# A change to a kernel

A Trainium2 kernel in raw Bass. Each change is traced through the code before it is run; then its result is given, and at the end why.

## The inputs

The reference program's inputs, by name, type and shape:

~~~text
x: float32 [1, 2048, 256]
ctx_1024: float32 [1, 1601, 256]
L0_attn_w_qkv: float32 [768, 256]
L0_attn_w_out: float32 [256, 256]
L0_attn_b_out: float32 [256]
L0_xattn_w_cq: float32 [256]
L0_xattn_b_cq: float32 []
L0_xattn_w_c: float32 [256]
L0_xattn_b_c: float32 []
L0_xattn_w_q: float32 [256]
L0_xattn_b_q: float32 []
L0_xattn_W_l: float32 [256, 1024]
L0_xattn_b_l: float32 [256]
L0_ffn_Wm: float32 [256, 256]
L0_ffn_bm: float32 [256]
L0_ffn_expert_emb: float32 [32, 16]
L0_ffn_W1: float32 [16, 32, 128]
L0_ffn_b1: float32 [16, 128]
L0_ffn_W2: float32 [16, 128, 32]
L0_ffn_b2: float32 [16, 32]
L0_ffn_Wo: float32 [256, 256]
L0_ffn_bo: float32 [256]
~~~

## The kernel

This version passes the check below. Parts that the changes do not touch are left out, as marked.

~~~python
from contextlib import ExitStack
import concourse.bass as bass
from concourse import mybir
F32 = mybir.dt.float32
F32R = mybir.dt.float32r
BF16 = mybir.dt.bfloat16
ALU = mybir.AluOpType
ACT = mybir.ActivationFunctionType
AX = mybir.AxisListType
P = 128
T = 2048
D = 256
KD = D // P
NB = T // P
CH = 512
NC = T // CH
BPC = CH // P
# ... lines 18 to 31 left out
FH, FD = 8, 32
NE, EI = 16, 128
EG = 4
NEG = NE // EG
# ... lines 36 to 39 left out
def at(i, n=1):
# ... lines 41 to 47 left out
class Chain:
# ... lines 49 to 53 left out
    def wait(self):
        self.eng.wait_ge(self.sem, self.base + self.n)
    def link(self, instruction):
        self.then(instruction)
        self.wait()
# ... lines 59 to 72 left out
class LayerNorm:
    def __init__(self, ph, name):
        self.stats, self.mv = ph.sb(name + "_stats", [P, NB, 6]), ph.sb(name + "_mv", [P, NB, 2])
        self.var, self.std, self.rstd = (ph.sb(f"{name}_{n}", [P, NB]) for n in ("var", "std", "rstd"))
        self.collected, self.var_ready, self.std_ready, self.rstd_ready, self.done = (
            ph.sem(f"{name}_{n}") for n in ("collected", "var_ready", "std_ready", "rstd_ready", "done"))
    def collect(self, dve, x, c):
# ... lines 80 to 87 left out
        dve.tensor_scalar(self.var[:, at_c], self.mv[:, at_c, 1], LN_EPS, None, ALU.add).then_inc(self.var_ready, 1)
# ... lines 89 to 92 left out
    def apply(self, dve, x, out, c):
        at_c = slice(c * BPC, (c + 1) * BPC)
        dve.wait_ge(self.std_ready, c + 1)
        dve.reciprocal(self.rstd[:, at_c], self.std[:, at_c]).then_inc(self.rstd_ready, 1)
        dve.wait_ge(self.rstd_ready, c + 1)
        for b in range(c * BPC, (c + 1) * BPC):
            dve.tensor_scalar(out[:, b, :], x[:, b, :], self.mv[:, b, 0:1], self.rstd[:, b:b + 1],
                              ALU.subtract, ALU.mult).then_inc(self.done, 1)
class Turn:
# ... lines 102 to 115 left out
    def high(self, act, hi, c, k, plain=None):
        n = c * KD + k
        act.wait_ge(self.turned, n + 1)
        if plain is not None:
            act.activation(plain, self.banks[n % 2], ACT.Copy)
        act.activation(hi, self.banks[n % 2], ACT.Copy).then_inc(self.high_done, 1)
    def low(self, dve, hi, lo, c, k):
        n = c * KD + k
        dve.wait_ge(self.high_done, n + 1)
        dve.tensor_tensor(lo, self.banks[n % 2], hi, ALU.subtract).then_inc(self.low_done, 1)
def phase_qkv(nc, io, keep):
    with Phase(nc, "qkv") as ph:
        x = ph.sb("x", [P, NB, D])
# ... lines 129 to 161 left out
        def _(dve):
# ... lines 163 to 166 left out
            def triple(n):
                dve.wait_ge(p1_ready, n + 1)
                dve.tensor_tensor(rem[:, n % 3, :], banks[:, QB + n % 3, :], parts[:, n % 3, 0, :], ALU.subtract)\
                    .then_inc(r1_ready, 1)
            def finish(n):
                dve.wait_ge(p2_ready, n + 1)
                dve.tensor_tensor(parts[:, n % 3, 2, :], rem[:, n % 3, :], parts[:, n % 3, 1, :], ALU.subtract)\
# ... lines 174 to 181 left out
            dve.tensor_tensor(wl[:, :, :], w[:, :, :], wh[:, :, :], ALU.subtract).then_inc(w_split, 1)
# ... lines 183 to 193 left out
            for b in range(1, NB, 2):
# ... lines 195 to 197 left out
        def _(act):
            def first(n):
# ... lines 200 to 202 left out
                act.activation(parts[:, n % 3, 0, :], banks[:, QB + n % 3, :], ACT.Copy).then_inc(p1_ready, 1)
            def second(n):
                act.wait_ge(r1_ready, n + 1)
                act.activation(parts[:, n % 3, 1, :], rem[:, n % 3, :], ACT.Copy).then_inc(p2_ready, 1)
# ... lines 207 to 213 left out
            act.activation(wh[:, :, :], w[:, :, :], ACT.Copy).then_inc(wh_done, 1)
# ... lines 215 to 217 left out
            for c in range(NC):
                for n in range(c * FT, (c + 1) * FT):
                    first(n)
                    if n >= 1:
                        second(n - 1)
                if c + 2 < NC:
                    high(c + 2)
            second(NQ - 1)
            for b in range(0, NB, 2):
                act.wait_ge(v_ready, b + 1)
                act.activation(keep["v"][:, b, :], banks[:, VB + b % 3, 0:D], ACT.Copy).then_inc(v_out_act, 1)
        @block.tensor
        def _(pe):
# ... lines 231 to 248 left out
            for b in range(NB):
# ... lines 250 to 256 left out
def max_tiles():
    return [(qb, c, min(CH, (qb + 1) * P - c * CH), h)
            for qb in range(NB) for c in range(qb // BPC + 1) for h in range(HG)]
def ring_items(steps, tiles, ahead, lag):
    ns, wait = len(steps), 6
    chunk_end = {max(u for u, tile in enumerate(tiles) if tile[0] // BPC == qc): qc for qc in range(NC)}
    def with_rows(run):
        items, pending = [], []
        for n, (a, u) in enumerate(run):
            items.append(("max", a, u))
            if u in chunk_end:
                pending.append((n + wait, ("rows", a, chunk_end[u])))
# ... lines 269 to 272 left out
    before = with_rows([(0, u) for u in range(ahead)])
    items = with_rows([(0, u) for u in range(ahead, len(tiles))] + [(1, u) for u in range(ahead)])
    cost = lambda item: 64 + tiles[item[2]][2] if item[0] == "max" else 300
    weights = [(CH - off + 64) * w for _, _, off in steps for w in (2, 1, 1)]
    plan, given, due, total = [[[], [], [], []] for _ in range(ns + lag)], 0.0, 0.0, sum(map(cost, items))
    for slot, weight in enumerate(weights):
        due += total * weight / sum(weights)
        while items and (given + cost(items[0]) / 2 <= due or slot == len(weights) - 1):
# ... lines 281 to 286 left out
def phase_attention(nc, io, keep):
    with Phase(nc, "att") as ph:
        qst, kst = ph.sb("qst", [P, NH * T], BF16), ph.sb("kst", [P, NH * T], BF16)
        vg = ph.sb("vg", [P, NB, HG, 32])
# ... lines 291 to 293 left out
        pmax = ph.sb("pmax", [P, HG * NB, NC])
# ... lines 295 to 303 left out
        S, O, RING = 0, 4, (5, 6, 7)
# ... lines 305 to 315 left out
        AHEAD = next(u for u, tile in enumerate(tiles) if tile[0] == NB - 5)
        before, plan = ring_items(steps, tiles, AHEAD, LAG)
        last_plan = [[[item for item in slot if not item[1]] for slot in step] for step in plan]
        flat = lambda p: [item for step in p for slot in step for item in slot]
        FIRST, ITEMS = len(before), len(flat(plan))
# ... lines 321 to 324 left out
        def rows_at(g, qc):
            if ("rows", 0, qc) in before:
                return before.index(("rows", 0, qc)) if g == 0 else FIRST + (g - 1) * ITEMS + flat(plan).index(("rows", 1, qc))
            return FIRST + g * ITEMS + flat(plan if g < NG - 1 else last_plan).index(("rows", 0, qc))
# ... lines 329 to 447 left out
        def _(act):
# ... lines 449 to 461 left out
            def copy_output(g, qc):
                act.wait_ge(pv_done, FREE + g * NS + last_step[qc] + 1)
                act.activation(osb[:, qc % 2, :], banks[:, O, :], ACT.Copy).then_inc(o_copied, 1)
# ... lines 465 to 468 left out
        def _(dve):
            def max_tile(r, u, bank):
                qb, c, width, h = tiles[u]
                n = h * NB + qb
# ... lines 473 to 475 left out
            def split_maxima(r, qc, reduced):
# ... lines 477 to 479 left out
                chain.link(dve.tensor_reduce(nmax[:, :, :], own, AX.X, ALU.max, negate=True))
                chain.link(dve.tensor_copy(npart[:, 0, :, :], nmax[:, :, :]))
                chain.link(dve.tensor_tensor(nrem[:, :, :], nmax[:, :, :], npart[:, 0, :, :], ALU.subtract))
                chain.link(dve.tensor_copy(npart[:, 1, :, :], nrem[:, :, :]))
                assert chain.n == CHAIN
                dve.tensor_tensor(npart[:, 2, :, :], nrem[:, :, :], npart[:, 1, :, :], ALU.subtract).then_inc(nm_split, 1)
# ... lines 486 to 494 left out
            def scale_output(g, qc, bank, n):
                dve.wait_ge(ring_read, FIRST + g * ITEMS + n)
                turned = banks[:, bank, :].rearrange("p (b h d) -> p b h d", b=BPC, h=HG)
                dve.reciprocal(rden[:, :, :], turned[:, :, :, HD]).then_inc(rden_ready, 1)
                dve.wait_ge(rden_ready, g * NC + qc + 1)
                return dve.tensor_tensor(keep["attn"][:, qc * BPC:(qc + 1) * BPC, at(g * (HG * HD), HG * HD)]
                                         .rearrange("p b (h d) -> p b h d", h=HG), turned[:, :, :, 0:HD],
                                         rden[:, :, :].unsqueeze(3).broadcast_to([P, BPC, HG, HD]), ALU.mult)
# ... lines 503 to 537 left out
def phase_projection(nc, io, keep):
    x1, cn, cT, ch, cl = (keep[n] for n in ("x1", "cn", "cT", "ch", "cl"))
    with Phase(nc, "proj") as ph:
# ... lines 541 to 569 left out
        def _(pool):
            pool.wait_ge(bias_in, 16)
            for b in range(NB):
                if b % BPC == 0:
                    pool.wait_ge(x_in[b // BPC], 16)
                pool.tensor_tensor(x1[:, b, :], x1[:, b, :], bias[:, :], ALU.add).then_inc(xb_done, 1)
            pool.wait_ge(ctx_high, 1)
            pool.tensor_tensor(keep["qTl"][:, :, :], qT, keep["qTh"][:, :, :], ALU.subtract).then_inc(ctx_low, 1)
            pool.wait_ge(ctx_high, 2)
            pool.tensor_tensor(keep["ql"][:, :, :], q, keep["qh"][:, :, :], ALU.subtract).then_inc(ctx_low, 1)
        @block.vector
        def _(dve):
# ... lines 582 to 584 left out
            dve.tensor_tensor(wl[:, :, :], w[:, :, :], wh[:, :, :], ALU.subtract).then_inc(w_split, 1)
# ... lines 586 to 593 left out
            for c in range(NC):
                for b in range(c * BPC, (c + 1) * BPC):
                    dve.wait_ge(o_ready, b + 1)
                    dve.wait_ge(xb_done, b + 1)
                    dve.tensor_tensor(x1[:, b, :], banks[:, 4 + b % 2, 0:D], x1[:, b, :], ALU.add).then_inc(o_added, 1)
# ... lines 599 to 607 left out
        def _(act):
# ... lines 609 to 618 left out
            for c in range(NC):
# ... lines 620 to 624 left out
                if c == 0:
                    act.wait_ge(qT_in, 16)
                    act.activation(keep["qTh"][:, :, :], qT, ACT.Copy).then_inc(ctx_high, 1)
                if c == NC - 1:
                    act.wait_ge(q_in, 16)
                    act.activation(keep["qh"][:, :, :], q, ACT.Copy).then_inc(ctx_high, 1)
# ... lines 631 to 658 left out
def phase_cross(nc, io, keep):
    cT = keep["cT"]
    with Phase(nc, "cross") as ph:
# ... lines 662 to 666 left out
        prob, total, rtotal = ph.sb("prob", [P, L]), ph.sb("total", [P, NB]), ph.sb("rtotal", [P, NB])
        pTh, pTl = ph.sb("pTh", [P, LB, P], F32R), ph.sb("pTl", [P, LB, P], F32R)
        banks = ph.ps("banks", [P, 8, CH])
        S, R, O = 0, 4, 6
        GROUPS = [list(range(t, min(t + 4, LB))) for t in range(0, LB, 4)]
# ... lines 672 to 689 left out
        def _(pool):
            pool.wait_ge(b_in, 16)
            for b in range(NB):
                pool.tensor_tensor(keep["x1"][:, b, :], keep["x1"][:, b, :], keep["bias_f"][:, :], ALU.add).then_inc(xb_done, 1)
# ... lines 694 to 696 left out
            pool.tensor_tensor(wl[:, KD:3 * KD, :], w[:, KD:3 * KD, :], wh[:, KD:3 * KD, :], ALU.subtract).then_inc(split_done, 1)
            pool.wait_ge(xb_done, NB)
            pool.wait_ge(split_done, 1)
        @block.vector
        def _(dve):
            def weigh(i, first=False):
                for k in range(KD):
                    dve.tensor_scalar(cw[:, k, :], cT[:, k, at(i * P, P)], wcol[:, 0, k:k + 1], wcol[:, 1, k:k + 1],
                                      ALU.mult, ALU.add).then_inc(cw_s, 1)
# ... lines 706 to 708 left out
                dve.tensor_tensor(cwl[:, :, :], cw[:, :, :], cwh[:, :, :], ALU.subtract).then_inc(cw_ready, 1)
            def context_term(i):
                if not isinstance(i, int):
                    dve.wait_ge(dots, 2 * i)
                dve.tensor_tensor(junk[:, :], keep["cn"][:, at(i), :].rearrange("p a d -> p (a d)"), wc[:, :],
                                  ALU.mult).then_inc(dots, 1)
                dve.wait_ge(dots, 2 * i + 1)
                dve.tensor_reduce(keep["rowc"][:, at(i)], junk[:, :], AX.X, ALU.add).then_inc(dots, 1)
# ... lines 717 to 720 left out
            def low(i):
                for g, ts in enumerate(GROUPS):
                    dve.wait_ge(high_done, i * NGR + g + 1)
                    r = rows(ts[-1])
                    dve.tensor_tensor(pTl[0:r, ts[0]:ts[-1] + 1, :], banks[0:r, R + g % 2, 0:len(ts) * P]
                                      .rearrange("p (t c) -> p t c", c=P), pTh[0:r, ts[0]:ts[-1] + 1, :],
                                      ALU.subtract).then_inc(low_done, 1)
            def normalise(i):
                dve.reciprocal(rtotal[:, at(i)], total[:, at(i)]).then_inc(r_ready, 1)
                dve.wait_ge(r_ready, i + 1)
                dve.wait_ge(o_ready, i + 1)
                dve.tensor_scalar(keep["c2q"][:, at(i), :].rearrange("p a d -> p (a d)"), banks[:, O, 0:D],
                                  rtotal[:, at(i)], None, ALU.mult).then_inc(o_done, 1)
# ... lines 734 to 739 left out
            with dve.Fori(1, NB - 1) as i:
# ... lines 741 to 745 left out
            low(NB - 2)
            maximum(NB - 1)
            normalise(NB - 2)
            dve.wait_ge(dots, 2 * (NB - 1))
            context_term(NB - 1)
            low(NB - 1)
            normalise(NB - 1)
        @block.scalar
        def _(act):
# ... lines 755 to 758 left out
            def high(i):
                for g, ts in enumerate(GROUPS):
                    act.wait_ge(turned, i * NGR + g + 1)
                    r = rows(ts[-1])
                    act.activation(pTh[0:r, ts[0]:ts[-1] + 1, :], banks[0:r, R + g % 2, 0:len(ts) * P]
                                   .rearrange("p (t c) -> p t c", c=P), ACT.Copy).then_inc(high_done, 1)
            exponent(0)
            with act.Fori(1, NB) as i:
                high(i - 1)
                exponent(i)
            high(NB - 1)
        @block.tensor
        def _(pe):
            CHUNKS = [(a, min(a + CH, LPAD)) for a in range(0, LPAD, CH)]
            def score(i, chunk, first=False):
                a, b = CHUNKS[chunk]
                if chunk == 0:
                    pe.wait_ge(cw_ready, i + 1)
                    if not first:
# ... lines 778 to 782 left out
            def turn(i, g, first=False):
# ... lines 784 to 796 left out
            for chunk in range(4):
                score(0, chunk, first=True)
            pe.wait_ge(in_, 32)
            with pe.Fori(1, NB) as i:
# ... lines 801 to 809 left out
            for g in range(NGR):
                turn(NB - 1, g)
            attend(NB - 1)
def phase_fuse(nc, io, keep):
    x1, cn, cT, ch, cl, c2q = (keep[n] for n in ("x1", "cn", "cT", "ch", "cl", "c2q"))
    with Phase(nc, "fuse") as ph:
        ident, ones, w, wh, wl, bs, rowc = (keep[n] for n in ("ident", "ones", "wf", "wfh", "wfl", "bs", "rowc"))
        e = ph.sb("e", [P, NB, 32])
        smax = ph.sb("smax", [P, NB])
        wm, gate = ph.sb("wm", [P, KD, D]), ph.sb("gate", [P, FH * NE // 2])
        one = ph.sb("one", [P, 8])
# ... lines 821 to 839 left out
        def _(pool):
# ... lines 841 to 844 left out
            pool.tensor_tensor(keep["wml"][:, :, :], wm[:, :, :], keep["wmh"][:, :, :], ALU.subtract).then_inc(route_split, 1)
            pool.tensor_tensor(keep["gl"][:, :], gate[:, :], keep["gh"][:, :], ALU.subtract).then_inc(route_split, 1)
            for n in range(NC * KD):
# ... lines 848 to 851 left out
                pool.tensor_tensor(ml[:, c % 2, k, :], mul[:, k, :], mh[:, c % 2, k, :], ALU.subtract).then_inc(ml_done, 1)
            pool.wait_ge(route_split, 4)
        @block.vector
        def _(dve):
            chain = Chain(dve, chain_s)
            dve.memset(e[:, :, :], 0.0).then_inc(e_zero, 1)
            def softmax_over_tokens():
                chain.link(dve.tensor_tensor(smax[:, :], rowc[:, :], keep["nmax"][:, :], ALU.subtract))
                for n in range(3):
                    chain.link(dve.tensor_scalar(smax[:, :], smax[:, :], bs[:, n:n + 1], None, ALU.add))
# ... lines 862 to 866 left out
            def fuse_weights():
                dve.wait_ge(sm_pe, 3)
                chain.link(dve.reciprocal(one[:, 4:5], banks[:, SM, P + 2:P + 3]))
                dve.wait_ge(sm_pe, 4)
                dve.tensor_scalar(q2c[:, :], banks[:, SM + 1, 0:D], one[:, 4:5], None, ALU.mult).then_inc(sm, 1)
                dve.wait_ge(sm_pe, 5)
                chain.link(dve.tensor_copy(q2col[:, :], banks[:, SM, 256:256 + KD]))
                for k in range(KD):
                    chain.then(dve.scalar_tensor_tensor(out=w[:, k, :], in0=w[:, 3 * KD + k, :], scalar=q2col[:, k:k + 1],
                                                        in1=w[:, k, :], op0=ALU.mult, op1=ALU.add))
                chain.wait()
                chain.link(dve.tensor_copy(wh[:, 0:KD, :], w[:, 0:KD, :]))
                dve.tensor_tensor(wl[:, 0:KD, :], w[:, 0:KD, :], wh[:, 0:KD, :], ALU.subtract).then_inc(w_fused, 1)
            def low_q(c, k):
# ... lines 881 to 884 left out
                dve.tensor_tensor(mul[:, k, :], turn_q.banks[n % 2], cT[:, k, tokens(c)], ALU.mult).then_inc(mul_done, 1)
# ... lines 886 to 893 left out
            for c in range(NC):
                for b in range(c * BPC, (c + 1) * BPC):
                    dve.wait_ge(z_ready, b + 1)
                    dve.tensor_tensor(x1[:, b, :], banks[:, 4 + b % 2, 0:D], x1[:, b, :], ALU.add).then_inc(z_added, 1)
# ... lines 898 to 906 left out
        def _(act):
            def high_q(c):
# ... lines 909 to 912 left out
                for k in range(KD):
                    act.wait_ge(mul_done, c * KD + k + 1)
                    act.activation(mh[:, c % 2, k, :], mul[:, k, :], ACT.Copy).then_inc(mh_done, 1)
            def high_n(c):
                for k in range(KD):
                    turn_n.high(act, keep["nh"][:, k, tokens(c)], c, k)
            act.wait_ge(sm, 3)
            act.wait_ge(e_zero, 1)
            act.activation(e[:, :, 0], smax[:, :], ACT.Exp, bias=one[:, 2:3], accum_out=one[:, 3:4]).then_inc(sm_e, 1)
            high_q(0)
            for c in range(NC):
                if c + 1 < NC:
                    high_q(c + 1)
                ln.root(act, c)
                if c >= 1:
                    high_n(c - 1)
            high_n(NC - 1)
        @block.tensor
        def _(pe):
            def softmax_over_tokens():
                pe.wait_ge(sm, 1)
                pe.transpose(banks[0:1, SM, 0:P], one[:, 0:1], ident[:, :]).then_inc(sm_pe, 1)
                pe.wait_ge(sm, 2)
                pe.matmul(banks[:, SM, P:P + 1], ones[0:1, :], one[0:1, 1:2], start=True, stop=True).then_inc(sm_pe, 1)
                pe.wait_ge(sm_e, 1)
                pe.matmul(banks[:, SM, P + 2:P + 3], ones[:, :], one[:, 3:4], start=True, stop=True).then_inc(sm_pe, 1)
                for b in range(NB):
                    j = b % 4
                    last = pe.matmul(banks[32 * j:32 * j + 32, SM + 1, 0:D], e[:, b, :], cn[:, b, :], start=b < 4, stop=b >= NB - 4)
                last.then_inc(sm_pe, 1)
                pe.wait_ge(sm, 4)
                for k in range(KD):
                    last = pe.matmul(banks[:, SM, 256 + k:257 + k], q2c[:, k * P:(k + 1) * P], ones[:, 0:1],
                                     start=True, stop=True)
                last.then_inc(sm_pe, 1)
            def turn_attended(c):
                for k in range(KD):
                    turn_q.turn(pe, c2q, c, k)
            def turn_norm(c):
                for k in range(KD):
                    turn_n.turn(pe, cn, c, k, ready=ln.done)
            def fuse(c):
                pe.wait_ge(ml_done, (c + 1) * KD)
                pe.wait_ge(turn_q.low_done, (c + 1) * KD)
                if c == 0:
                    pe.wait_ge(w_fused, 1)
                for b in range(c * BPC, (c + 1) * BPC):
                    if b >= 2:
                        pe.wait_ge(z_added, b - 1)
                    tok, own = slice(b * P, (b + 1) * P), slice((b % BPC) * P, (b % BPC + 1) * P)
                    terms = [(qTh[:, c % 2, k, own], qTl[:, c % 2, k, own], wh[:, KD + k, :], wl[:, KD + k, :])
                              for k in range(KD)]
                    terms += [(mh[:, c % 2, k, own], ml[:, c % 2, k, own], wh[:, 2 * KD + k, :], wl[:, 2 * KD + k, :])
                              for k in range(KD)]
                    terms += [(ch[:, k, tok], cl[:, k, tok], wh[:, k, :], wl[:, k, :]) for k in range(KD)]
                    split_product(pe, banks[:, 4 + b % 2, 0:D], terms).then_inc(z_ready, 1)
            turn_attended(0)
            softmax_over_tokens()
            for c in range(NC):
                if c + 1 < NC:
                    turn_attended(c + 1)
                fuse(c)
                if c >= 1:
                    turn_norm(c - 1)
            turn_norm(NC - 1)
def phase_route(nc, io, keep):
    nh, nl, stack, wT = (keep[n] for n in ("nh", "nl", "stack", "wT"))
    with Phase(nc, "route") as ph:
        identb = ph.sb("identb", [P, P], BF16)
        wh, wl, gh, gl, bcol, iota = (keep[n] for n in ("wmh", "wml", "gh", "gl", "bcol", "iota"))
        HE = FH * NE
        th, tl = ph.sb("th", [P, 2, KD, CH], F32R), ph.sb("tl", [P, 2, KD, CH], F32R)
        G = BPC * FH
        row = {n: ph.sb(n, [P, G, NE]) for n in ("wgt", "rem")}
        rows = keep["attn"][:, :, :].rearrange("p b d -> p (b d)").rearrange("p (n g e) -> p n g e", g=G, e=NE)
        row.update((n, rows[:, i, :, :]) for i, n in enumerate(("shifted", "expd", "eq", "cand", "first", "rest", "second", "chosen")))
        col = {n: ph.sb(n, [P, G]) for n in ("max", "sum", "rsum", "top", "pick")}
        free = keep["v"][:, :, :].rearrange("p b d -> p (b d)")
        w1f = free[0:96, 0:NE * EI]
        wof = free[:, NE * EI:NE * EI + KD * D].rearrange("p (k d) -> p k d", k=KD)
# ... lines 993 to 1001 stand in the diff
        HB = BPC // 2
        def half(a, x):
            return a[:, x * (G // 2):(x + 1) * (G // 2)]
        def wide(name, x):
            return half(row[name], x).rearrange("p (b q h) e -> p b q (h e)", b=HB, q=FH // 2)
        def part(x, n):
            return parts[:, x * HB:(x + 1) * HB, :, n, :]
        block = ph.stack.enter_context(nc.Block())
        @block.sync
        def _(sp):
            for dst, name in ((w1f, "w1"), (keep["b1"][:, :], "b1"), (keep["b2"][:, :], "b2"), (keep["sum_w"][:, :], "sum_w"),
                              (keep["w2"][:, :, :], "w2")):
                sp.dma_start(dst, io[name]).then_inc(ffn_in, 16)
            sp.dma_start(keep["bias"][:, :], io["bo"].partition_broadcast(P)).then_inc(ffn_in, 16)
            sp.dma_start(wof, io["wo"].rearrange("(k p) f -> p k f", p=P)).then_inc(ffn_in, 16)
            for c in range(NC):
                sp.wait_ge(th_done, (c + 1) * KD)
                sp.wait_ge(tl_done, (c + 1) * KD)
                for rows, src in enumerate((th, tl, th)):
                    for h in range(4):
                        sp.dma_start(stack[rows * FD:(rows + 1) * FD, c * KD:(c + 1) * KD, h, :].bitcast(F32),
                                     src[h * FD:(h + 1) * FD, c % 2, :, :].bitcast(F32)).then_inc(stacked[c % 2], 16)
            for s in stacked:
                sp.wait_ge(s, 12 * 16 * NC // 2)
            sp.wait_ge(ffn_in, 112)
        @block.gpsimd
# ... lines 1028 to 1046 stand in the diff
                    if c >= 1:
                        pool.wait_ge(p2_done, 2 * c + x - 1)
                        pool.wait_ge(p3_done, 2 * c + x - 1)
                    pool.tensor_tensor(wide("rem", x), wide("wgt", x), part(x, 0), ALU.subtract).then_inc(rem_done, 1)
# ... lines 1051 to 1069 stand in the diff
            pool.wait_ge(x_added, NB)
        @block.vector
        def _(dve):
            chains = (Chain(dve, chain0), Chain(dve, chain1))
            indices = iota[:, :].unsqueeze(1).broadcast_to([P, G // 2, NE])
            spread = lambda name, x: half(col[name], x).unsqueeze(2).broadcast_to([P, G // 2, NE])
            def link(do):
                for x, chain in enumerate(chains):
                    if chain.n:
                        chain.wait()
                    chain.then(do(x))
            def largest(out, of):
                link(lambda x: dve.tensor_reduce(half(col[out], x), half(row[of], x), AX.X, ALU.max))
            def pick_first(out):
                largest("pick", "cand")
                link(lambda x: dve.tensor_tensor(half(row[out], x), half(row["cand"], x), spread("pick", x), ALU.is_equal))
            def pair(n):
                dve.wait_ge(th_done, n + 1)
                c, k = n // KD, n % KD
                dve.scalar_tensor_tensor(out=tl[:, c % 2, k, :], in0=banks[:, X + n % 2, :], scalar=bcol[:, k:k + 1],
                                         in1=th[:, c % 2, k, :], op0=ALU.add, op1=ALU.subtract).then_inc(tl_done, 1)
            for k in range(KD):
                pair(k)
            for c in range(NC):
                gates = banks[:, GB + c % 2, :].rearrange("p (g e) -> p g e", e=NE)
                dve.wait_ge(g_ready, c + 1)
                link(lambda x: dve.tensor_reduce(half(col["max"], x), half(gates, x), AX.X, ALU.max))
                for x in range(2):
                    chains[x].wait()
                    dve.tensor_tensor(half(row["shifted"], x), half(gates, x), spread("max", x), ALU.subtract).then_inc(shifted, 1)
# ... lines 1100 to 1107 stand in the diff
                largest("top", "rest")
                if c + 1 < NC:
                    for k in range(KD):
# ... lines 1111 to 1127 stand in the diff
                act.wait_ge(h_ready, n + 1)
                c, k = n // KD, n % KD
                if c >= 2:
                    act.wait_ge(stacked[c % 2], 12 * 16 * (c // 2))
                    act.wait_ge(g_ready, c - 1)
                act.activation(th[:, c % 2, k, :], banks[:, X + n % 2, :], ACT.Identity,
                               bias=bcol[:, k:k + 1]).then_inc(th_done, 1)
            for k in range(KD):
                high(k)
# ... lines 1137 to 1148 stand in the diff
                        act.wait_ge(turned, c)
                    act.activation(part(x, 0), wide("wgt", x), ACT.Copy).then_inc(p1_done, 1)
                for x in range(2):
                    act.wait_ge(rem_done, 2 * c + x + 1)
                    act.activation(part(x, 1), wide("rem", x), ACT.Copy).then_inc(p2_done, 1)
                act.wait_ge(turned, c + 1)
                for q in range(FH // 2):
                    src = banks[0:96, TB + q // 2, :].bitcast(BF16)[:, (q % 2) * CH:(q % 2 + 1) * CH]
                    act.activation(wT[:, c * 2 + q // 2, q % 2, :], src, ACT.Copy).then_inc(copied, 1)
        @block.tensor
        def _(pe):
            def product(c):
                for k in range(KD):
                    n = c * KD + k
                    if n >= 2:
                        pe.wait_ge(tl_done, n - 1)
                    feat = slice(k * P, (k + 1) * P)
                    split_product(pe, banks[:, X + n % 2, :], [(wh[:, j, feat], wl[:, j, feat], nh[:, j, tokens(c)],
                                                                nl[:, j, tokens(c)]) for j in range(KD)]).then_inc(h_ready, 1)
            def gate(c):
                pe.wait_ge(tl_done, (c + 1) * KD)
                for b in range(BPC):
                    for k in range(KD):
                        tok, at_ = slice(b * P, (b + 1) * P), b * P + k * (HE // 2)
                        last = split_product(pe, banks[:, GB + c % 2, at_:at_ + HE // 2],
                                             [(th[:, c % 2, k, tok], tl[:, c % 2, k, tok], gh[:, :], gl[:, :])])
                last.then_inc(g_ready, 1)
            def turn(c):
                pe.wait_ge(p3_done, 2 * c + 2)
                if c >= 1:
                    pe.wait_ge(copied, c * (FH // 2))
                else:
                    pe.wait_ge(identb_in, 32)
                for q in range(FH // 2):
                    dst = banks[0:96, TB + q // 2, :].bitcast(BF16)
                    for b in range(BPC):
                        last = pe.transpose(dst[:, (q % 2) * CH + b * P:(q % 2) * CH + (b + 1) * P],
                                            parts[:, b, q, :, :].rearrange("p a e -> p (a e)"), identb[:, :])
                last.then_inc(turned, 1)
            product(0)
            gate(0)
            product(1)
            for c in range(NC):
                if c + 1 < NC:
                    gate(c + 1)
                if c + 2 < NC:
                    product(c + 2)
                turn(c)
def phase_experts(nc, io, keep):
    nh, nl, stack, wT, x2 = (keep[n] for n in ("nh", "nl", "stack", "wT", "x1"))
    acc = keep["v"][:, 0:8, :].rearrange("p (q h c) d -> p q h (c d)", q=2, h=2)
    prod = keep["v"][:, 8:16, :].rearrange("p (q h c) d -> p q h (c d)", q=2, h=2)
    hid0 = keep["attn"][:, :, :].rearrange("p (e h c) d -> p e h (c d)", e=EG, h=2)
    high, low = (a[:, :, :].rearrange("p k t -> p (k t)") for a in (nh, nl))
    R = KD * NC
    NST = 2 * NEG
    NX = NST * EG
    with Phase(nc, "ffn") as ph:
        w1, w2, b1, b2, spread_w, sum_w, woh, wol, bias = (keep[n] for n in (
            "w1", "w2", "b1", "b2", "spread_w", "sum_w", "woh", "wol", "bias"))
        hid1 = ph.sb("hid1", [P, EG, 2, CH])
        hid = (hid0, hid1)
        wide = ph.sb("wide", [P, 2, 2, CH])
        banks = ph.ps("banks", [P, 8, CH])
        combined = ph.sb("combined", [P, CH])
        A, B, W = 0, 6, 7
        a_ready, gelu_done, b_ready, wide_ready, wide_copied, prod_ready, \
            added, sum_ready, comb_out, comb_high, comb_low, out_ready, out_added, stored = map(ph.sem, (
                "a_ready", "gelu_done", "b_ready", "wide_ready",
                "wide_copied", "prod_ready", "added", "sum_ready", "comb_out", "comb_high", "comb_low", "out_ready",
                "out_added", "stored"))
        block = ph.stack.enter_context(nc.Block())
        NHALF = 2 * NST
        COMBINE = (13, 5)
        def back(r, j, by):
            return (r, j - by) if j >= by else (r - 1, j - by + NHALF)
        def pair_of(x):
            return x % 3
        def earlier_tiles(x):
            last = x - 3 if x >= 3 else max(y for y in range(NX) if pair_of(y) == x) - NX
# ... lines 1229 to 1240 left out
        def _(pool):
            def add(r, n):
# ... lines 1243 to 1246 left out
                pool.tensor_tensor(acc[:, q, :, :], acc[:, q, :, :], prod[:, n % 2, :, :], ALU.add).then_inc(added, 1)
            with pool.Fori(0, R) as r:
                for n in range(NST):
                    if n % NEG:
                        add(r, n)
        @block.tensor
        def _(pe):
            def first(r, n, e):
# ... lines 1255 to 1257 left out
                for h in range(2):
                    last = pe.matmul(banks[:, A + 2 * pair_of(x) + h, :], w1[:, g * EG + e, :],
# ... lines 1260 to 1268 left out
            def second(r, i):
# ... lines 1270 to 1284 left out
            def round_(loop, lone=False):
                for j in range(NHALF):
                    r = fresh(pe, loop, R - 1, 1)
                    for e in range(2):
                        first(r, j // 2, 2 * (j % 2) + e)
# ... lines 1290 to 1296 left out
                    if j >= 2 or not lone:
                        second(*back(r, j, 2))
# ... lines 1299 to 1303 left out
            second(R - 1, NHALF - 2)
            widen(R - 1, NHALF - 1)
            second(R - 1, NHALF - 1)
            combine(R - 1, 1, R * NHALF)
            pe.wait_ge(comb_low, 2 * R)
            for b in range(NB):
# ... lines 1310 to 1312 left out
                for k in range(KD):
                    own = at(((b // BPC) * KD + k) * CH + (b % BPC) * P, P)
                    terms.append((high[:, own], low[:, own], woh[:, k, :], wol[:, k, :]))
# ... lines 1316 to 1335 left out
        def _(dve):
# ... lines 1337 to 1340 left out
            def weigh(r, i):
# ... lines 1342 to 1353 left out
                dve.scalar_tensor_tensor(out=dst[:, h, :], in0=banks[:, B, :], scalar=b2[:, g:g + 1],
                                         in1=wide[:, n % 2, h, :], op0=ALU.add, op1=ALU.mult).then_inc(prod_ready, 1)
# ... lines 1356 to 1360 left out
            def split_combined(r, q):
# ... lines 1362 to 1365 left out
                dve.tensor_tensor(low[rows, own], combined[rows, :], high[rows, own], ALU.subtract).then_inc(comb_low, 1)
# ... lines 1367 to 1390 left out
            for b in range(NB):
                dve.wait_ge(out_ready, b + 1)
                dve.tensor_tensor(x2[:, b, :], banks[:, A + b % 2, 0:D], x2[:, b, :], ALU.add).then_inc(out_added, 1)
# ... lines 1394 to 1400 left out
def program(nc, io, stop_after=99):
    keep = {}
    with ExitStack() as stack:
        def sb(name, shape, dt=F32):
            keep[name] = stack.enter_context(nc.sbuf_tensor("keep_" + name, shape, dt))
        for name in ("v", "attn"):
            sb(name, [P, NB, D])
# ... lines 1408 to 1410 left out
        sb("x1", [P, NB, D])
# ... lines 1412 to 1414 left out
        for name, shape, dt in (("wmh", [P, KD, D], F32R), ("wml", [P, KD, D], F32R), ("gh", [P, FH * NE // 2], F32R),
                                ("gl", [P, FH * NE // 2], F32R), ("bcol", [P, KD], F32), ("iota", [P, NE], F32)):
            sb(name, shape, dt)
        with ExitStack() as inner:
            keep["cT"] = inner.enter_context(nc.sbuf_tensor("keep_cT", [P, KD, T], F32))
            for name, shape, dt in (("nmax", [P, NB], F32), ("wcol", [P, 2, KD], F32), ("rowc", [P, NB], F32), ("wf", [P, LB, D], F32),
# ... lines 1421 to 1431 left out
        for name, shape, dt in (("w1", [96, NE, EI], F32R), ("w2", [P, NE, FD], F32), ("b1", [P, NE], F32), ("b2", [P, NEG], F32),
                                ("spread_w", [96, 2 * NEG, P], BF16), ("sum_w", [P, FD], F32), ("woh", [P, KD, D], F32R),
                                ("wol", [P, KD, D], F32R), ("bias", [P, D], F32)):
# ... lines 1435 to 1437 left out
def host_inputs(inputs):
# ... lines 1439 to 1456 left out
    gate = np.zeros((4, FD, 4, NE), np.float32)
    for h in range(4):
        gate[h, :, h, :] = f("expert_emb")
    a["gate"] = gate.reshape(P, 4 * NE)
    a["iota"] = np.tile(np.arange(NE, 0, -1, dtype=np.float32), (P, 1))
    a["w1"] = np.tile(f("W1").transpose(1, 0, 2).reshape(FD, NE * EI), (3, 1))
# ... lines 1463 to 1465 left out
    spread = np.zeros((3, 2, NE, 2, NEG, EG, FD), np.float32)
    for h in range(2):
        for e in range(NE):
            spread[:, h, e, h, e // EG, e % EG, :] = 1.0
    a["spread_w"] = spread.reshape(96, 2 * NEG, P)
# ... lines 1471 to 1492 left out
~~~

## The check

Each version is built for the chip and then run in the instruction-level simulator with its race detector on. The run must end, and the outputs must be finite and agree with the reference within bounds. A version can fail by a data race, a semaphore race, a deadlock, NaN or inf, wrong values, a read of memory that it has not written, or a refusal by the build. The simulator fills memory that was never written with NaN and refuses most reads of bytes that still belong to an earlier tile.

## Change 1, to the kernel above

~~~diff
--- before.py
+++ after.py
@@ -993,9 +993,9 @@
         parts = ph.sb("parts", [P, BPC, FH // 2, 3, 2 * NE], BF16)
         banks = ph.ps("banks", [P, 8, CH])
         X, GB, TB = 0, 2, 4
-        x_added, picked, chosen, rsum_ready, chain0, chain1, h_ready, th_done, tl_done, stacked0, stacked1, g_ready, shifted, expd, weighed, \
+        x_added, chain0, chain1, h_ready, th_done, tl_done, stacked0, stacked1, g_ready, shifted, expd, weighed, \
             rem_done, p1_done, p2_done, p3_done, turned, copied, identb_in, ffn_in, ffn_split = map(ph.sem, (
-                "x_added", "picked", "chosen", "rsum_ready", "chain0", "chain1", "h_ready", "th_done", "tl_done", "stacked0", "stacked1",
+                "x_added", "chain0", "chain1", "h_ready", "th_done", "tl_done", "stacked0", "stacked1",
                 "g_ready", "shifted", "expd", "weighed", "rem_done", "p1_done", "p2_done", "p3_done", "turned", "copied",
                 "identb_in", "ffn_in", "ffn_split"))
         stacked = (stacked0, stacked1)
@@ -1028,19 +1028,6 @@
         def _(pool):
             pool.dma_start(identb[:, :], io["ident"]).then_inc(identb_in, 16)
             pool.dma_start(keep["spread_w"][:, :, :], io["spread_w"]).then_inc(identb_in, 16)
-            def weights(c):
-                for x in range(2):
-                    pool.wait_ge(picked, 2 * c + x + 1)
-                    pool.tensor_tensor(half(row["chosen"], x), half(row["first"], x), half(row["second"], x), ALU.add).then_inc(chosen, 1)
-                for x in range(2):
-                    pool.wait_ge(chosen, 4 * c + x + 1)
-                    pool.wait_ge(expd, 2 * c + x + 1)
-                    pool.tensor_tensor(half(row["chosen"], x), half(row["chosen"], x), half(row["expd"], x), ALU.mult).then_inc(chosen, 1)
-                for x in range(2):
-                    pool.wait_ge(chosen, 4 * c + x + 3)
-                    pool.wait_ge(rsum_ready, 2 * c + x + 1)
-                    pool.tensor_tensor(half(row["wgt"], x), half(row["chosen"], x), half(col["rsum"], x).unsqueeze(2)
-                                       .broadcast_to([P, G // 2, NE]), ALU.mult).then_inc(weighed, 1)
             def remainders(c):
                 for x in range(2):
                     pool.wait_ge(p1_done, 2 * c + x + 1)
@@ -1051,19 +1038,19 @@
                 for x in range(2):
                     pool.wait_ge(p2_done, 2 * c + x + 1)
                     pool.tensor_tensor(part(x, 2), wide("rem", x), part(x, 1), ALU.subtract).then_inc(p3_done, 1)
-            w1, flat = keep["w1"], "p e i -> p (e i)"
-            pool.wait_ge(ffn_in, 112)
-            pool.tensor_copy(w1[:, :, :].rearrange(flat), w1f).then_inc(ffn_split, 1)
-            pool.tensor_copy(keep["woh"][:, :, :], wof).then_inc(ffn_split, 1)
-            pool.wait_ge(ffn_split, 2)
-            pool.tensor_tensor(w1[64:96, :, :].rearrange(flat), w1f[64:96, :], w1[64:96, :, :].rearrange(flat),
-                               ALU.subtract).then_inc(ffn_split, 1)
-            pool.wait_ge(ffn_split, 3)
-            pool.tensor_tensor(keep["wol"][:, :, :], wof, keep["woh"][:, :, :], ALU.subtract).then_inc(ffn_split, 1)
-            for c in range(NC):
-                weights(c)
+            def split_ffn_weights():
+                w1, flat = keep["w1"], "p e i -> p (e i)"
+                pool.wait_ge(ffn_split, 2)
+                pool.wait_ge(p3_done, 2)
+                pool.tensor_tensor(w1[64:96, :, :].rearrange(flat), w1f[64:96, :], w1[64:96, :, :].rearrange(flat),
+                                   ALU.subtract).then_inc(ffn_split, 1)
+                pool.wait_ge(ffn_split, 3)
+                pool.tensor_tensor(keep["wol"][:, :, :], wof, keep["woh"][:, :, :], ALU.subtract).then_inc(ffn_split, 1)
+            for c in range(NC):
                 remainders(c)
-                for b in range(c * BPC, (c + 1) * BPC):
+                if c == 0:
+                    split_ffn_weights()
+                for b in list(range(NB))[max(c - 1, 0) * NB // 2:c * NB // 2] if c < NC - 1 else ():
                     pool.tensor_tensor(keep["x1"][:, b, :], keep["x1"][:, b, :], keep["bias"][:, :], ALU.add).then_inc(x_added, 1)
             pool.wait_ge(identb_in, 32)
             pool.wait_ge(ffn_split, 4)
@@ -1100,8 +1087,6 @@
                 dve.wait_ge(shifted, 2 * c + 2)
                 link(lambda x: dve.scalar_tensor_tensor(out=half(row["cand"], x), in0=half(row["shifted"], x), scalar=0.0,
                                                         in1=indices, op0=ALU.is_equal, op1=ALU.mult))
-                if c >= 1:
-                    dve.wait_ge(weighed, 2 * c)
                 pick_first("first")
                 link(lambda x: dve.scalar_tensor_tensor(out=half(row["rest"], x), in0=half(row["first"], x), scalar=NEGBIG,
                                                         in1=half(row["shifted"], x), op0=ALU.mult, op1=ALU.add))
@@ -1111,17 +1096,17 @@
                         pair((c + 1) * KD + k)
                 link(lambda x: dve.tensor_tensor(half(row["eq"], x), half(row["rest"], x), spread("top", x), ALU.is_equal))
                 link(lambda x: dve.tensor_tensor(half(row["cand"], x), half(row["eq"], x), indices, ALU.mult))
-                largest("pick", "cand")
-                for x in range(2):
-                    chains[x].wait()
-                    dve.tensor_tensor(half(row["second"], x), half(row["cand"], x), spread("pick", x), ALU.is_equal).then_inc(picked, 1)
+                pick_first("second")
                 dve.wait_ge(expd, 2 * c + 2)
                 link(lambda x: dve.tensor_reduce(half(col["sum"], x), half(row["expd"], x), AX.X, ALU.add))
+                link(lambda x: dve.tensor_tensor(half(row["chosen"], x), half(row["first"], x), half(row["second"], x), ALU.add))
+                link(lambda x: dve.reciprocal(half(col["rsum"], x), half(col["sum"], x)))
+                link(lambda x: dve.tensor_tensor(half(row["chosen"], x), half(row["chosen"], x), half(row["expd"], x), ALU.mult))
                 for x in range(2):
                     chains[x].wait()
                     if c >= 1:
-                        dve.wait_ge(weighed, 2 * c + x - 1)
-                    dve.reciprocal(half(col["rsum"], x), half(col["sum"], x)).then_inc(rsum_ready, 1)
+                        dve.wait_ge(rem_done, 2 * c + x - 1)
+                    dve.tensor_tensor(half(row["wgt"], x), half(row["chosen"], x), spread("rsum", x), ALU.mult).then_inc(weighed, 1)
         @block.scalar
         def _(act):
             def high(n):
@@ -1137,12 +1122,14 @@
             for c in range(NC):
                 for x in range(2):
                     act.wait_ge(shifted, 2 * c + x + 1)
-                    if c >= 1:
-                        act.wait_ge(weighed, 2 * c + x - 1)
                     act.activation(half(row["expd"], x), half(row["shifted"], x), ACT.Exp).then_inc(expd, 1)
                 if c + 1 < NC:
                     for k in range(KD):
                         high((c + 1) * KD + k)
+                if c == 0:
+                    act.wait_ge(ffn_in, 112)
+                    act.activation(keep["w1"][:, :, :].rearrange("p e i -> p (e i)"), w1f, ACT.Copy).then_inc(ffn_split, 1)
+                    act.activation(keep["woh"][:, :, :], wof, ACT.Copy).then_inc(ffn_split, 1)
                 for x in range(2):
                     act.wait_ge(weighed, 2 * c + x + 1)
                     if c >= 1:
~~~

### Trace

1. The diff, hunk by hunk.
 - Semaphores `picked`, `chosen`, `rsum_ready` leave both the target list and the name list.
 - `weights(c)` leaves GpSimd, and its three operations move to the Vector engine.
 - Of the `ffn` split, the two copies into `w1` and `woh` move to the Scalar engine. The two subtractions stay on GpSimd, after `remainders(0)`.
 - The `x1 + bias` loop gets a new slice.
 - Vector loses `dve.wait_ge(weighed, 2 * c)`. `second`, `chosen`, `rsum` and the product with `expd` become chain links, and `wgt` waits on `rem_done`.
 - Scalar loses its `weighed` wait before `Exp`, and at `c == 0` gains `ffn_in` 112 and two copies.

2. Names. After the removal the targets are x_added, chain0, chain1, h_ready, th_done, tl_done, stacked0, stacked1, g_ready, shifted, expd, weighed (12) plus nine from `rem_done` to `ffn_split`, making 21. The strings list the same 21 in the same order. The printed phase uses none of the three removed names any more.

3. Is `bias` covered, and does the slice reach every block? With NB = 16 and NC = 4: c=0 gives [0:0], c=1 gives [0:8], c=2 gives [8:16], and c=3 gives `()`. That is 16 increments, each block once, which meets `pool.wait_ge(x_added, NB)`. GpSimd no longer waits on `ffn_in`. Before its first add, at c=1, it has passed `pool.wait_ge(ffn_split, 2)`. Scalar raises that count only after `act.wait_ge(ffn_in, 112)`. SP starts 5 + 1 + 1 = 7 transfers, 7 × 16 = 112, so every byte has landed, `bias`, `w1f` and `wof` included. The Trainium skill's DMA page says only the full increment means the data landed, and 112 is the full sum of all seven.

4. The `ffn_split` semaphore now has two incrementing engines. Could the wait for 2 be met by a mixture? GpSimd's first increment comes after its own wait for 2, so values 1 and 2 can only be Scalar's. Value 3 is GpSimd's `w1[64:96]` subtraction and value 4 is `wol`. The waits for 3 and 4 therefore each have one possible source. The in-place subtraction on partitions 64 to 95 reads `w1` after Scalar's copy completed. The operands are SBUF only, so GpSimd is allowed them. Shapes for the Scalar copies are [96, 2048] into [96, 16·128] and [128, 2, 256] into [128, 2, 256]. Both outputs are existing F32R tiles, as `wh` and `pTh` already are for a Scalar `Copy`.

5. Does the Vector chain order the moved arithmetic? `link` does `if chain.n: chain.wait()` and then `chain.then(do(x))`, so each half's operation waits for all earlier links of that half. In order: `second`, then `sum`, `chosen = first + second`, `rsum`, `chosen *= expd`. Each reads what earlier links wrote. `expd` is covered by `dve.wait_ge(expd, 2 * c + 2)` ahead of `sum`. The final `chains[x].wait()` covers `chosen` and `rsum` before `wgt`. `spread("rsum", x)` has shape [P, 16, 16], matching `half(row["wgt"], x)`.

6. Is `wgt` overwritten while being read? At c=1, x=0 the wait is `rem_done` ≥ 1; x=1 needs 2. At c=3 they are 5 and 6. The count 2c+x−1 is exactly the remainder of (c−1, x). That remainder itself waited for `p1_done` 2(c−1)+x+1, so Scalar's read of `wgt` is finished too. GpSimd reads `wgt` after `p1_done`, which follows Scalar's wait on `weighed`, so the write-to-read order also passes through. c=0 has no earlier reader.

7. The removed Vector wait `weighed` ≥ 2c guarded `first` and `second` against GpSimd. Their only reader is now the `chosen` link on Vector, and every later link of that half waits past it. The `wgt` operation, however, is outside the chain and reads `chosen` and `rsum`. Can the next trip overwrite them first? A wait or an explicit drain between them must be found. At trip c+1 the first write to `sum`, `chosen` or `rsum` stands behind `expd` ≥ 2c+4. Scalar produces that count only after it has left trip c, in which it waited for `weighed` 2c+1 and 2c+2. For c=0: `expd` 4 follows `weighed` 2. Both `wgt` operations are complete before the overwrite.

8. The removed Scalar wait guarded `expd` against its readers. The readers in trip c are the `sum` link and the `chosen` product, both before `weighed`. Scalar's trip c waits `weighed` 2c+2 before trip c+1's `Exp`, so the removed wait was already implied. `shifted` in the next trip is written after Vector passed `expd` 2c+2, so Scalar's reading is over, and its Vector readers are chain links.

9. Could the new waits form a cycle? Trip 0: Vector raises `shifted` 2, Scalar does `Exp` and `high(2)`, `high(3)`. These need `h_ready` 3 and 4 from `product(1)`, which needs `tl_done` 1 and 2 from the opening pairs. Scalar then waits `ffn_in`, which depends only on SP transfers issued before SP's first wait. Vector runs pairs 2 and 3 after `th_done` 3 and 4, and finishes `wgt`. Scalar gives `p1_done` 1, 2; GpSimd `rem_done` 1, 2; Scalar `p2_done` 1, 2; GpSimd `p3_done` 1, 2; TensorE `turned` 1. TensorE reaches `turn(0)` after `gate(1)` (`tl_done` 4) and `product(2)` (`tl_done` 3, 4), all supplied. GpSimd's `ffn_split` 2 came before `weighed` was consumed, and `p3_done` 2 is its own.

10. Trip 1: Vector's `rem_done` 1 and 2 come from trip 0 on GpSimd, and neither waits on trip 1. Trip 3: `rem_done` 5, 6 come from `remainders(2)`, reached after the `x1` adds, which need nothing further. `gate` and `product` depend on pairs that Vector issues before its `wgt` wait, so no loop closes.

11. Other reused buffers. `tl` at pair n waits `th_done`, for which Scalar has waited `stacked` and `g_ready`; untouched. `parts` piece 2 stands behind `p2_done`, behind `turned`; untouched. `w1f` lies in `keep["v"]` elements 0 to 2047 and `wof` in 2048 to 2559; nothing else printed in this phase writes there.

12. Weighing. No unordered access, ambiguous increment or cycle appeared, and the arithmetic is the same fp32 formula in the same order. The riskiest new access is the next trip's write of `chosen` and `rsum` against the unchained `wgt` read. It is closed by `dve.wait_ge(expd, 2 * c + 2)` together with Scalar's `act.wait_ge(weighed, 2 * c + x + 1)`. The forecast is a pass.

Verdict before the run: it passes the check (chance of passing: 88 in 100).

### Result

The version passed the check.

## Why change 1 passed

A near version failed with a data race:

~~~text
RaceCondition: Serialization hazard (Pool instruction with Q7 core 4 reading SBUF partitions 64-79 then Pool instruction with Q7 core 0 reading SBUF partitions 64-79): the earlier instruction is Pool instruction #69 and engine Pool is only synchronized with Pool instructions through #67 when the current instruction issues; two Q7 cores both reading, or both writing, the same 16 SBUF partitions at the same time can corrupt data and hang the Pool engine (seen on trn2 hardware). Make the Pool engine wait for the earlier instruction's completion before it issues the current one.
Earlier instruction:
[cut]
~~~

From that version to this one (the hunks that bear on the fault; 6 others are left out):

~~~diff
--- before.py
+++ after.py
@@ -1055,4 +1042,5 @@
                 w1, flat = keep["w1"], "p e i -> p (e i)"
                 pool.wait_ge(ffn_split, 2)
+                pool.wait_ge(p3_done, 2)
                 pool.tensor_tensor(w1[64:96, :, :].rearrange(flat), w1f[64:96, :], w1[64:96, :, :].rearrange(flat),
                                    ALU.subtract).then_inc(ffn_split, 1)
~~~

The fragile place is the GpSimd subtraction on `w1[64:96, :, :]`. Its operand starts at partition 64 and, as the message shows, the cores are counted from there, so core 0 reads 64-79, while a full-width instruction uses core 4 there. The message gives the deciding rule: the Pool engine must wait for the earlier instruction before issuing the other.

In the kernel before the change, `ffn_split` 2 counted Pool's own two copies, so `pool.wait_ge(ffn_split, 2)` gave that order. Here Scalar makes the copies, the count says nothing about Pool, and `remainders(0)` runs just before. Its last instructions, the subtractions into `part(x, 2)`, read all partitions. `pool.wait_ge(p3_done, 2)` waits for both, and `pool.wait_ge(ffn_split, 3)` orders the full-width `wol` subtraction afterwards.

The near version lacks the `p3_done` line. Its message fits: Pool is synchronized through #67, likely the second `rem_done` subtraction, implied by `p2_done` 2. #69 is then likely the second `p3_done` subtraction and the later instruction the `w1[64:96]` one; the message's instruction listing is cut. The near version's hunks for the products that left GpSimd are not printed; if it still makes them on GpSimd, those of trip 0 must precede `remainders(0)`, which waits for `weighed` through `p1_done`, and then they do not explain this pair.

On a chip. No chip run of this version is shown, and a pass in the simulator leaves that open.

The trace in hindsight. The forecast was right, but no step saw the closest risk. Step 4 treated the `w1[64:96]` subtraction only as a read after Scalar's copy, and step 9 mentioned "`p3_done` 2 is its own" only for deadlock. Step 12 named the `chosen` and `rsum` overwrite as riskiest; its closing lines hold, yet the near version's fault lies in the Pool order.

Step 7 is false in "Their only reader is now the `chosen` link": `first` is also read by the `rest` link. Both are chain links, so the order stands. Step 5's "Each reads what earlier links wrote" does not hold for `sum`, which reads only `expd`, written by Scalar; the wait on `expd` that the step names next covers it. The other counts recheck: 21 semaphores, 112, `rem_done` 1, 2, 5, 6, `expd` 2c+4. The pass settles the deadlock and ordering doubts of steps 4 to 10 for the simulator only.

To carry over. When work that a semaphore counted moves from GpSimd to another engine, check that GpSimd still waits for its own last full-width instruction before one whose operand starts at another partition, since the cores are then counted differently.
